# A change to a kernel

A Trainium2 kernel in raw Bass. Each change is traced through the code before it is run; then its result is given, and at the end why.

## The inputs

From the reference program:

~~~python
kernel_name = 'mk_xattn_ffn_d2_seqx_r8_c143a3'
~~~

The reference program's inputs, by name, type and shape:

~~~text
x: float32 [2, 256, 128]
ctx_1024: float32 [2, 512, 128]
mask_BxS2_bf1: bool [2, 512]
L0_xattn_Wq: float32 [128, 128]
L0_xattn_Wk: float32 [128, 128]
L0_xattn_Wv: float32 [128, 128]
L0_xattn_Wo: float32 [128, 128]
L0_xattn_bo: float32 [128]
L0_ffn_W_router: float32 [128, 8]
L0_ffn_b_router: float32 [8]
L0_ffn_W1: float32 [8, 128, 512]
L0_ffn_b1: float32 [8, 512]
L0_ffn_W2: float32 [8, 512, 128]
L0_ffn_b2: float32 [8, 128]
L1_xattn_cos: float32 [512, 32]
L1_xattn_sin: float32 [512, 32]
L1_xattn_ln_lat_g: float32 [128]
L1_xattn_ln_lat_b: float32 [128]
L1_xattn_ln_ctx_g: float32 [128]
L1_xattn_ln_ctx_b: float32 [128]
L1_xattn_Wq: float32 [128, 1024]
L1_xattn_Wkv: float32 [128, 2048]
L1_xattn_Wo: float32 [1024, 128]
L1_xattn_bo: float32 [128]
L1_ffn_weight: float32 [128, 128]
L1_ffn_bias: float32 [128]
~~~

## The kernel

This version passes the check below. Parts that the changes do not touch are left out, as marked.

~~~python
import math
from contextlib import ExitStack
import numpy as np
import concourse.bass as bass
from concourse import mybir
P = 128
B, S, S2, D = 2, 256, 512, 128
T, C = B * S, B * S2
TT, CT = T // P, C // P
QT, KT = S // P, S2 // P
H = 16
DK0 = D // H
DK1 = 64
HALF = DK1 // 2
PAIRS = H // 2
G = H // 4
E, FF, FT = 8, 4 * D, 4
# ... lines 18 to 21 left out
ALL_ROWS = MAX_ROW + NPART
NEG = 1.0e10
# ... lines 24 to 30 stand in the diff
ZROWS = DK0 + 1
MXRING = 6
def build(nc, a, out):
    f32, f32r, bf16, u8 = mybir.dt.float32, mybir.dt.float32r, mybir.dt.bfloat16, mybir.dt.uint8
    ALU, ACT, AX = mybir.AluOpType, mybir.ActivationFunctionType, mybir.AxisListType
    ctx = ExitStack()
    with ctx:
        def sb(name, shape, dt=f32):
            return ctx.enter_context(nc.sbuf_tensor(name, shape, dt))
        def over(name, shape, dt, offset):
            return nc.alloc_sbuf_tensor_at(name, shape, dt, offset=offset)
        def next_at():
            return (nc.sbuf_base + 31) // 32 * 32
        def sem(name):
            return ctx.enter_context(nc.semaphore(name))
# ... lines 46 to 63 stand in the diff
        reg_z = sb("reg_z", [P, 4096])
        kf = reg_z[:, 0:1024]
# ... lines 66 to 70 left out
        kparts1 = reg_z[:, 3200:3200 + 768].bitcast(bf16).rearrange("p (j t) -> p j t", j=NPART)
        reg_y = sb("reg_y", [P, 384])
# ... lines 73 to 89 stand in the diff
        wq1 = ctx_tok[:, :, :].rearrange("p c d -> p (c d)")
        ctxT = sb("ctxT", [P, C])
        x = sb("x", [P, TT, D])
        xb = sb("xb", [P, TT, D])
        xb_flat = xb[:, :, :].rearrange("p t d -> p (t d)")
        y = sb("y", [P, TT, D])
        yT = sb("yT", [P, T])
# ... lines 97 to 108 stand in the diff
        mpart = sb("mpart", [16, NPART, C // 16], bf16)
        small = sb("small", [P, SMALL])
# ... lines 111 to 114 left out
        b2 = sb("b2", [E, D])
# ... lines 116 to 118 left out
        ones = sb("ones", [P, P])
# ... lines 120 to 123 left out
        st = sb("st", [P, CT + TT, 6])
        mv = sb("mv", [P, CT + TT, 2])
        ve = sb("ve", [P, CT + TT])
        rstd = sb("rstd", [P, CT + TT])
        shift = sb("shift", [P, CT])
# ... lines 129 to 132 left out
        rs1 = sb("rs1", [P, 2, S])
# ... lines 134 to 145 left out
        st2 = [ctx.enter_context(nc.psum_tensor(f"st{i}", [P, 1024], f32)) for i in range(2)]
        b4, b5, b6, b7 = (ctx.enter_context(nc.psum_tensor(f"b{i}", [P, 512], f32)) for i in (4, 5, 6, 7))
        bank = [st2[0][:, 0:512], st2[0][:, 512:1024], st2[1][:, 0:512], st2[1][:, 512:1024],
                b4[:, :], b5[:, :], b6[:, :], b7[:, :]]
# ... lines 150 to 162 left out
        tr = sem("tr")
        k0_ps, q0_ps, v0_ps = sem("k0_ps"), sem("q0_ps"), sem("v0_ps")
        q0_f, v0_sb = sem("q0_f"), sem("v0_sb")
# ... lines 166 to 170 left out
        ctx_shift, ctx_normed = sem("ctx_shift"), sem("ctx_normed")
        ctxn = sem("ctxn")
        v1_ps, v1_sb = sem("v1_ps"), sem("v1_sb")
        mx_ps, mx_done = sem("mx_ps"), sem("mx_done")
        misc_ps, misc_done = sem("misc_ps"), sem("misc_done")
# ... lines 176 to 192 stand in the diff
        block = ctx.enter_context(nc.Block())
        order = []
        maxima = [("mx", g // 2, 8 * (g % 2) + 2 * j + t) for g in range(G) for t in range(QT) for j in range(4)]
        maxima += [("mx", q, i) for q in range(B, 2 * B) for i in range(H)]
# ... lines 197 to 203 stand in the diff
            if order[-1] == ("st", H):
                order.append(("mt", 3))
        values_left = list(range(2 * CT))
        v1_bank, v1_after = {}, {}
        bank_user = {6: None, 7: None}
        def next_values(n, at):
            for _ in range(n):
                v = values_left.pop(0)
                v1_bank[v], v1_after[v] = at, bank_user[at]
                bank_user[at] = ("v1", v)
                order.append(("v1", v))
# ... lines 215 to 235 stand in the diff
            next_maxima(1)
            if u > 4 and u % 4 == 3:
                order.append(("pv", u // 4 - 1, 3))
            if u in tail_at:
                order.append(tail_at[u])
# ... lines 241 to 247 stand in the diff
            if n == 0:
                order.append(("b2", 0))
# ... lines 250 to 304 stand in the diff
                sp.dma_start(dst, src).then_inc(s, 16)
# ... lines 306 to 320 left out
            for b in range(B):
# ... lines 322 to 338 left out
                for i in range(NPART):
                    sp.dma_start(Qs[i * STACK:(i + 1) * STACK, b, :, :].rearrange("p h t -> p (h t)"),
                                 q_scr[b, i].rearrange("(d h) t -> d (h t)", h=H)[:, None, :]
                                 .broadcast_to([DK0, NPART, H * S])).then_inc(stack[b], 16)
            for q in range(2 * B):
                b, h0 = q // 2, 8 * (q % 2)
                sp.wait_ge(mt_parts, q + 1)
                for j in range(NPART):
                    sp.dma_start(Qs[MAX_ROW + j:MAX_ROW + j + 1, b, h0:h0 + 8, :].rearrange("j h (t n) -> j (h t) n", t=QT),
                                 maxpart[:, q, j, :]).then_inc(max_rows[q], 16)
# ... lines 349 to 372 stand in the diff
            sp.wait_ge(stored, 16)
        @block.gpsimd
        def _(pool):
            steps = [0]
            def link(ins):
                steps[0] += 1
                ins.then_inc(pool_step, 1)
                pool.wait_ge(pool_step, steps[0])
# ... lines 381 to 431 left out
            for item in order:
# ... lines 433 to 441 left out
                elif kind == "ln1":
                    _, b, i = item
# ... lines 444 to 448 left out
                    nc.gpsimd.tensor_tensor(xb[:, b * QT:(b + 1) * QT, :], x[:, b * QT:(b + 1) * QT, :],
                                            bias1[:, None, :].broadcast_to([P, QT, D]), ALU.add).then_inc(xbias, 1)
                elif kind == "kp":
                    n = item[1]
# ... lines 453 to 471 stand in the diff
                    pool.wait_ge(x_new, 2 * B + b + 1)
                    nc.gpsimd.tensor_tensor(xb[:, b * QT:(b + 1) * QT, :], x[:, b * QT:(b + 1) * QT, :],
                                            bias2[:, None, :].broadcast_to([P, QT, D]), ALU.add).then_inc(xbias, 1)
        @block.scalar
        def _(act):
            def load(dst, src, s):
                act.dma_start(dst, src).then_inc(s, 16)
# ... lines 479 to 493 left out
            for i in range(2):
                act.wait_ge(qz0_ps, i + 1)
                nc.scalar.activation(qz0[:, 2 * i:2 * i + 2, :], bank[6 + i].rearrange("p (g q) -> p g q", g=2), ACT.Identity,
                                     scale=1.0 / math.sqrt(DK0), bias=row[:, 3:4]).then_inc(qz0_sb, 1)
# ... lines 498 to 502 left out
            nc.scalar.activation(qf[:, S:2 * S], bank[7][:, 0:S], ACT.Copy, scale=1.0 / math.sqrt(DK0)).then_inc(q0_f, 1)
# ... lines 504 to 506 left out
            for i in range(2):
                act.wait_ge(v0_ps, i + 1)
                nc.scalar.activation(v0[:, 4 * i:4 * i + 4, :, 0:DK0],
# ... lines 510 to 519 stand in the diff
                nc.scalar.activation(ctxT[:, 512 * i:512 * i + 512], bank[6 + i], ACT.Identity,
                                     scale=lncol[:, 2:3], bias=lncol[:, 3:4]).then_inc(ctxn, 1)
            for item in order:
# ... lines 523 to 525 left out
                elif kind == "st":
# ... lines 527 to 530 left out
                    if u == 1:
                        act.wait_ge(mx_done, UNITS)
# ... lines 533 to 536 left out
                    elif u == 12:
                        load(wk1[:, :, :], a["wk1"].rearrange("p (n c) -> p n c", n=2 * G), in_wk)
# ... lines 539 to 544 stand in the diff
                    if g == 0:
                        act.wait_ge(stack[1], 16 * 2 * NPART)
                    nc.scalar.activation(o0[:, g, :], bank[6][:, 0:S], ACT.Copy).then_inc(o0_sb, 1)
# ... lines 548 to 552 left out
                elif kind == "hid":
                    n = item[1]
                    for f in range(FT):
                        act.wait_ge(h_ps, n * FT + f + 1)
                        if n >= 2:
                            act.wait_ge(y_ps, n - 1)
                        nc.scalar.activation(hT[:, n % 2, f, :], bank[f][:, 0:S], ACT.Relu,
                                             bias=b1[:, n % E, f:f + 1]).then_inc(h_sb, 1)
                elif kind == "l1t":
                    b = item[1]
# ... lines 563 to 591 stand in the diff
            def link(ins):
                steps[0] += 1
                ins.then_inc(dve_step, 1)
                dve.wait_ge(dve_step, steps[0])
# ... lines 596 to 645 left out
            nc.vector.tensor_tensor(kf[:, S2:2 * S2], bank[4], maskb[:, S2:2 * S2], ALU.mult).then_inc(kf_sb, 1)
            mx = 0
            for item in order:
                kind = item[0]
                if kind == "mx":
                    _, q, i = item
                    mx += 1
# ... lines 653 to 662 stand in the diff
                elif kind == "mt":
                    q = item[1]
                    take(item)
                    src = bank[7][0:H, 0:P]
                    dst = maxpart[:, q, :, :]
# ... lines 668 to 678 left out
                elif kind == "t2":
                    b = item[1]
                    take(item)
                    nc.vector.tensor_copy(oT0[:, b * S:(b + 1) * S], bank[7][:, 0:S]).then_inc(misc_done, 1)
                elif kind in ("wo", "w1o"):
                    b = item[1]
                    dve.wait_ge(xbias, 1 if kind == "wo" else 1 + B)
                    take(item)
                    if item == ("w1o", 0):
# ... lines 688 to 694 stand in the diff
                        nc.vector.tensor_tensor(x[:, b * QT:(b + 1) * QT, :],
                                                bank[7][:, 0:S].rearrange("p (t d) -> p t d", t=QT),
                                                xb[:, b * QT:(b + 1) * QT, :], ALU.add).then_inc(misc_done, 1)
                    dve.wait_ge(misc_done, misc[item])
# ... lines 699 to 759 left out
                elif kind == "kp":
                    n = item[1]
# ... lines 762 to 784 stand in the diff
                        norm_apply(y, x if i == 1 else y, b * QT, QT)
                    if i == 1:
                        dve.wait_ge(normed, norm[item])
# ... lines 788 to 807 stand in the diff
                        link(nc.vector.scalar_tensor_tensor(out=qw[:, 0, :], in0=wf[:, :], scalar=sc[:, 4:5],
                                                            in1=qw[:, 1, :], op0=ALU.is_gt, op1=ALU.subtract))
# ... lines 810 to 823 left out
        def _(pe):
            def mm(o, l, r, start=True, stop=True):
                return nc.tensor.matmul(o, l, r, start=start, stop=stop)
            def transposes(src, first, tiles, dst):
                for t in range(tiles):
# ... lines 829 to 834 stand in the diff
                    pe.wait_ge(v1_sb, v1_after[n][1] + 1)
                mm(bank[v1_bank[n]], ctxT[:, (n // 2) * P:(n // 2 + 1) * P],
                   wv1[:, 512 * (n % 2):512 * (n % 2) + 512]).then_inc(v1_ps, 1)
            def free(item):
                if misc[item] > 1:
                    pe.wait_ge(misc_done, misc[item] - 1)
# ... lines 841 to 866 left out
            mm(bank[4], l0w[:, 1, :], ctxT[:, S2:2 * S2]).then_inc(k0_ps, 1)
            pe.wait_ge(yT_sb, 2)
            pe.wait_ge(qz0_sb, 2)
            mm(bank[7][:, 0:S], l0w[:, 0, :], yT[:, S:2 * S]).then_inc(q0_ps, 1)
            mx = 0
            for item in order:
# ... lines 873 to 878 stand in the diff
                    _, q, i = item
                    b, h, t = q // 2, 8 * (q % 2) + i // 2, i % 2
                    mx += 1
                    if b == 0:
# ... lines 883 to 889 left out
                        if mx > MXRING:
                            pe.wait_ge(mx_done, mx - MXRING)
                        mm(bank[mx_bank(mx - 1)], qz0[r:r + ZROWS, h // 4, t * P:(t + 1) * P],
                           kz[r:r + ZROWS, h // 4, :]).then_inc(mx_ps, 1)
                        continue
                    if mx == UNITS + 1:
# ... lines 896 to 902 stand in the diff
                        for c in range(4):
# ... lines 904 to 922 stand in the diff
                    u = item[1]
                    b, h = u // H, u % H
                    if u % 8 == 0:
                        pe.wait_ge(max_rows[u // 8], 16 * NPART)
                    if u == 0:
                        pe.wait_ge(mx_done, UNITS)
# ... lines 929 to 936 left out
                elif kind == "pv":
                    _, g, k = item
# ... lines 939 to 956 left out
                elif kind == "t2":
# ... lines 958 to 961 left out
                    last.then_inc(misc_ps, 1)
                elif kind == "wo":
# ... lines 964 to 966 left out
                    last.then_inc(misc_ps, 1)
# ... lines 968 to 973 stand in the diff
                    pe.wait_ge(in_small, 16)
                    for t in range(QT):
                        last = mm(bank[7][:, t * E:(t + 1) * E], yT[:, (b * QT + t) * P:(b * QT + t + 1) * P], wr[:, :])
                    last.then_inc(misc_ps, 1)
# ... lines 978 to 1015 left out
                elif kind == "kp":
                    n = item[1]
                    b, g = n // G, n % G
                    if n == 0:
                        pe.wait_ge(in_wk, 16)
                        pe.wait_ge(o0_sb, B * G + 1)
                    else:
                        pe.wait_ge(rot_m, n)
                    for part in range(2):
                        last = mm(bank[6 + part], wk1[:, 2 * g + part, :], ctxT[:, b * S2:(b + 1) * S2])
# ... lines 1026 to 1103 stand in the diff
                pe.wait_ge(sc_sb, 2 + b)
# ... lines 1105 to 1114 left out
def kernel(**inputs):
    import concourse.bacc as bacc
    from concourse.bass_utils import run_bass_kernel_spmd
# ... lines 1118 to 1124 stand in the diff
           np.broadcast_to(v["L0_ffn_b_router"].reshape(1, E), (P, E))], axis=1)
    arrays = {
# ... lines 1127 to 1131 left out
        "small": small,
        "lncol": np.stack([v["L1_xattn_ln_" + n] for n in ("lat_g", "lat_b", "ctx_g", "ctx_b")], axis=1),
# ... lines 1134 to 1141 stand in the diff
    aps = {n: nc.dram_tensor("in_" + n, a.shape, mybir.dt.from_np(a.dtype), kind="ExternalInput").ap()
           for n, a in arrays.items()}
# ... lines 1144 to 1147 left out
~~~

## The check

Each version is built for the chip and then run in the instruction-level simulator with its race detector on. The run must end, and the outputs must be finite and agree with the reference within bounds. A version can fail by a data race, a semaphore race, a deadlock, NaN or inf, wrong values, a read of memory that it has not written, or a refusal by the build. The simulator fills memory that was never written with NaN and refuses most reads of bytes that still belong to an earlier tile.

## Change 1, to the kernel above

~~~diff
--- before.py
+++ after.py
@@ -24,7 +24,8 @@
 EPS = 1e-5
 CLIP = 11.0
 RING = 8
-RING1 = 6
+GROUPS = B * G
+WHOLE = PAIRS - 2
 UNITS = B * H
 MAGIC = 1.5 * 2.0 ** 23
 SMALL = 4 * D + E * FT + 2 * E
@@ -46,18 +47,15 @@
         k_scr = nc.dram_tensor("k_scr", (B, DK0, NPART, H, S2), bf16, kind="Internal").ap()
         q_scr = nc.dram_tensor("q_scr", (B, NPART, P, S), bf16, kind="Internal").ap()
         m_scr = nc.dram_tensor("m_scr", (NPART, C), bf16, kind="Internal").ap()
-        reg_k_at = next_at()
         reg_k = sb("reg_k", [P, 8192])
         Ks = reg_k[:, :].bitcast(bf16).rearrange("p (b h t) -> p b h t", b=B, h=H)
-        kst0 = over("kst0", [P, H, S2], f32r, reg_k_at)
+        keys1 = reg_k[:, :].rearrange("p (b g w t) -> p b g w t", b=B, g=G, w=2)
         reg_q = sb("reg_q", [P, 4096])
         Qs = reg_q[:, :].bitcast(bf16).rearrange("p (b h t) -> p b h t", b=B, h=H)
-        rk1 = reg_q[:, :].rearrange("p (g h t) -> p g h t", g=G, h=2)
         wo1 = reg_q[:, 0:PAIRS * D].rearrange("p (a d) -> p a d", a=PAIRS)
         reg_p = sb("reg_p", [P, RING * 1024])
         prob = reg_p[:, :].rearrange("p (r n) -> p r n", r=RING)
         rot = reg_p[:, :].rearrange("p (r h w n) -> p r h w n", r=G, h=2, w=2)
-        kround = reg_p[:, 6144:8192].rearrange("p (r n) -> p r n", r=4)
         qz = reg_p[:, 0:512].rearrange("p (t d) -> p t d", t=TT)
         qzb = reg_p[:, 512:768].bitcast(bf16).rearrange("p (t d) -> p t d", t=TT)
         qzT = reg_p[:, 768:1024].bitcast(bf16)
@@ -73,17 +71,13 @@
         qparts1 = reg_y[:, :].bitcast(bf16).rearrange("p (j t) -> p j t", j=NPART)
         o0 = reg_z[:, 0:2048].rearrange("p (g q) -> p g q", g=B * G)
         hT = reg_z[:, 2048:4096].rearrange("p (r f t) -> p r f t", r=2, f=FT)
-        oT1 = reg_z[:, :].rearrange("p (b a t) -> p b a t", b=B, a=PAIRS)
+        oT1 = reg_z[:, :].rearrange("p (b g w t) -> p b g w t", b=B, g=G, w=2)
         w1_at = next_at()
         w1 = sb("w1", [P, E, FF])
+        pair_sum = over("pair_sum", [P, 2, 4, 2 * S], f32, w1_at)
         w2_at = next_at()
         w2 = sb("w2", [P, E, FT, D])
         wv1 = reg_p[:, 7168:8192]
-        kz = over("kz", [P, G, S2], f32, w1_at)
-        qz0 = over("qz0", [P, G, S], f32, w1_at + 4 * G * S2)
-        wz = over("wz", [P, 2, G, P], f32, w1_at + 4 * G * (S2 + S))
-        zmask = over("zmask", [P, S2], f32, w2_at)
-        kst1 = [over(f"kst1_{i}", [P, H // 2, S2], f32r, at) for i, at in enumerate((w1_at, w2_at))]
         v1 = sb("v1", [P, CT, H * DK1])
         v0 = sb("v0", [P, CT, H, DK0 + 1])
         ctx_tok = sb("ctx_tok", [P, CT, D])
@@ -97,12 +91,14 @@
         l0w = sb("l0w", [P, 4, D])
         wk1_at = next_at()
         wk1 = sb("wk1", [P, 2 * G, P])
-        sums = ctxT[:, :].rearrange("p (r q) -> p r q", r=4)
-        half_sums = v0[:, :, :, :].rearrange("p c h d -> p (c h d)")[:, 0:2 * S].rearrange("p (k q) -> p k q", k=2)
         reg_r_at = next_at()
         reg_r = sb("reg_r", [P, 2 * S2])
         cosT, sinT = reg_r[:, 0:S2], reg_r[:, S2:2 * S2]
-        qq = [over(f"qq{i}", [P, 2, 2 * S], f32r, at) for i, at in enumerate((wk1_at, reg_r_at))]
+        kz = over("kz", [P, G, S2], f32, w1_at)
+        qz0 = over("qz0", [P, G, S], f32, w1_at + 4 * G * S2)
+        wz = over("wz", [P, 2, G, P], f32, w1_at + 4 * G * (S2 + S))
+        zmask = over("zmask", [P, S2], f32, w2_at)
+        qq = [over(f"qq{i}", [P, 2, S], f32, at) for i, at in enumerate((wk1_at, reg_r_at))]
         maskb = sb("maskb", [P, C], u8)
         mask16 = sb("mask16", [16, C // 16], u8)
         mval = sb("mval", [16, 2, C // 16])
@@ -176,17 +172,15 @@
         mt_parts = sem("mt_parts")
         max_rows = [sem(f"max_rows{q}") for q in range(2 * B)]
         st_ps, st_exp = sem("st_ps"), sem("st_exp")
-        clipped, summed = sem("clipped"), sem("summed")
         pv0, o0_sb = sem("pv0"), sem("o0_sb")
         yT_sb = sem("yT_sb")
         rt_lg, rt_ex, rt_w = sem("rt_lg"), sem("rt_ex"), sem("rt_w")
         h_ps, h_sb, y_ps, y_acc = sem("h_ps"), sem("h_sb"), sem("y_ps"), sem("y_acc")
-        rot_m, rkey_sb = sem("rot_m"), sem("rkey_sb")
-        kh_sb, kl_sb = sem("kh_sb"), sem("kl_sb")
-        kst_out = [[sem(f"kst{b}_out{i}") for i in range(2)] for b in range(B)]
+        rot_m, keys1_sb = sem("rot_m"), sem("keys1_sb")
         xbias, x_new = sem("xbias"), sem("x_new")
-        q1_ps, qh_sb, ql_sb = sem("q1_ps"), sem("qh_sb"), sem("ql_sb")
-        pv1, o1_sb = sem("pv1"), sem("o1_sb")
+        q1_ps, q1_sb = sem("q1_ps"), sem("q1_sb")
+        s1_ps, exp1, clipped, halves_added = sem("s1_ps"), sem("exp1"), sem("clipped"), sem("halves_added")
+        sum_ps, rs1_sb, o1_ps, o1_sb = sem("sum_ps"), sem("rs1_sb"), sem("o1_ps"), sem("o1_sb")
         sc_ps, sc_sb = sem("sc_ps"), sem("sc_sb")
         qz_sb, qz_ps, qzT_sb, f_ps, fin = (sem(n) for n in ("qz_sb", "qz_ps", "qzT_sb", "f_ps", "fin"))
         stored = sem("stored")
@@ -197,7 +191,7 @@
         def next_maxima(n):
             for _ in range(min(n, len(maxima))):
                 order.append(maxima.pop(0))
-                if order[-1] == ("mx", 2, 3):
+                if order[-1] == ("mx", 2, 1):
                     order.append(("mt", 1))
                 elif order[-1] == ("mx", 3, 3):
                     order.append(("mt", 2))
@@ -215,21 +209,27 @@
                 at = 13 - at
         for burst in range(2 * G):
             order.extend(maxima.pop(0) for _ in range(4))
-            if burst == 1:
-                order.append(("ctx",))
-            if burst == 4:
-                next_values(1, 6)
+            if burst == 0:
+                order += [("shift",), ("v0",)]
+            elif burst == 1:
+                order.append(("ct", 0))
+            elif burst == 2:
+                order.append(("ct", 1))
+            if burst == 5:
                 mt_after = bank_user[7]
                 order.append(("mt", 0))
                 bank_user[7] = ("mt", 0)
-            elif burst >= 2:
-                next_values(2 if burst < 6 else 3, 7 if burst == 7 else 6)
-        next_values(len(values_left), 6)
+                next_values(2, 6)
+            elif burst >= 3:
+                next_values(2, 6)
+        values_end = bank_user[7]
         tail = [[("t1", b * QT), ("t1", b * QT + 1), ("t2", b), ("wo", b), ("yt", b), ("rt", b), ("wt", b), ("b2", b)]
                 for b in range(B)]
         tail_at = dict(zip((20, 21, 22, 24, 27, 29), tail[0]))
         for u in range(UNITS):
             order.append(("st", u))
+            if values_left and u < 6:
+                order.append(("v1m", values_left.pop(0)))
             next_maxima(1)
             if u > 4 and u % 4:
                 order.append(("pv", u // 4 - 1, u % 4 - 1))
@@ -241,7 +241,7 @@
         order += [("pv", 2 * G - 1, k) for k in range(KT)]
         order += [("hid", 0), ("wt", 0)]
         left = list(tail[1])
-        kp_at = {1: 0, 2: 1, 4: 2, 6: 3, 9: 4, 10: 5, 11: 6, 12: 7}
+        kp_at = {1: 0, 2: 1, 4: 2, 6: 3, 8: 4, 10: 5, 12: 6, 13: 7}
         for n in range(B * E):
             if n + 1 < B * E:
                 order.append(("hid", n + 1))
@@ -250,55 +250,42 @@
             if n in kp_at:
                 order.append(("kp", kp_at[n]))
             order.append(("yy", n))
-            if kp_at.get(n - 1, G) < G:
-                order.append(("ks", kp_at[n - 1]))
             if n < E:
                 order.append(left.pop(0))
             if E - 1 <= n < E + 2:
                 order.append(("ln1", 0, n - E + 1))
             if n == E + 2:
                 order.append(("l1t", 0))
-            if n >= B * E - 2:
-                order.append(("q1", n - B * E + 2))
-        for n in range(UNITS // 2):
-            for e in range(2):
-                order.append(("s1", 2 * n + e))
-                if n == 0 and e == 0:
-                    order.append(("ln1", 1, 0))
-            if n + 2 < UNITS // 2:
-                order.append(("q1", n + 2))
-            if n < 2:
-                order.append(("ln1", 1, n + 1))
+            if n == B * E - 2:
+                order.append(("q1", 0))
+        for n in range(GROUPS):
+            order.append(("s1", n, 0))
+            if n < 3:
+                order.append(("ln1", 1, n))
+            if n + 1 < GROUPS:
+                order.append(("q1", n + 1))
+            if n:
+                order.append(("su", n - 1))
+            order.append(("s1", n, 1))
             if n:
                 order.append(("o1", n - 1))
-            if n < G:
-                order.append(("ks", G + n))
             if n == 2:
                 order.append(("l1t", 1))
-            if n == PAIRS + 2:
+            if n == G + 1:
                 order.append(("w1o", 0))
-        order += [("w1p", 0, 3), ("o1", UNITS // 2 - 1), ("w1p", 3, PAIRS - 1), ("w1o", 1)]
+        order += [("su", GROUPS - 1), ("w1p",), ("o1", GROUPS - 1), ("w1o", 1)]
         misc = {}
         norm = {}
         for item in order:
-            if item[0] in ("mt", "t1", "t2", "wo", "yt", "rt", "wt", "b2", "kp", "l1t", "w1o"):
+            if item[0] in ("mt", "v1m", "t1", "t2", "wo", "yt", "rt", "wt", "b2", "kp", "l1t", "w1o"):
                 misc[item] = len(misc) + 1
             if item[0] in ("wo", "w1o") or item[0] == "ln1" and item[2]:
                 norm[item] = 3 + len(norm)
         def mx_bank(n):
             return n % MXRING if n < UNITS else 4 + n % 2
-        def key_parts(i):
-            if i < G:
-                return rot[:, i, :, 1, :], rot[:, i, :, 0, :]
-            i -= G
-            return kround[:, 2 * (i % 2):2 * (i % 2) + 2, :], rk1[:, i // 2 * 2:i // 2 * 2 + 2, i % 2, :]
-        def stacked(b, h):
-            return kst0[:, h, :] if b == 0 else kst1[h // (H // 2)][:, h % (H // 2), :]
-        def stacked_half(b, g, j, part, half):
-            r = part * DK1 + half * HALF
-            if b == 0:
-                return kst0[r:r + HALF, 4 * g + j:4 * g + j + 5:4, :].bitcast(f32)
-            return kst1[g // 2][r:r + HALF, j:j + 5:4, :].bitcast(f32)
+        def pair_probs(n, half, pair):
+            first = 4 * (n % 2) + 2 * pair
+            return prob[:, first:first + 2, half * 2 * S:(half + 1) * 2 * S]
         @block.sync
         def _(sp):
             def load(dst, src, s):
@@ -349,24 +336,6 @@
             sp.wait_ge(tr, 4)
             sp.dma_start(wq1, a["wq1"]).then_inc(in_wq, 16)
             sp.wait_ge(st_ps, UNITS)
-            for i in range(G // 2):
-                sp.wait_ge(kl_sb, 2 * i + 2)
-                for half in range(2):
-                    for part in range(2):
-                        for j in range(4):
-                            sp.dma_start(stacked_half(0, 2 * i, j, part, half),
-                                         rot[HALF * j:HALF * (j + 1), 2 * i:2 * i + 2, half, 1 - part, :]
-                                         ).then_inc(kst_out[0][i], 16)
-            sp.wait_ge(h_ps, B * E * FT)
-            sp.wait_ge(y_ps, B * E)
-            for i in range(G):
-                sp.wait_ge(kl_sb, G + i + 1)
-                for part in range(2):
-                    for j in range(4):
-                        sp.dma_start(stacked_half(1, i // 2 * 2, j, part, i % 2),
-                                     key_parts(G + i)[part][HALF * j:HALF * (j + 1), :, :]).then_inc(kst_out[1][i % 2], 16)
-            for i in range(2):
-                sp.wait_ge(kst_out[1][i], 16 * 8)
             sp.dma_start(wo1, a["wo1"]).then_inc(in_wo, 16)
             sp.wait_ge(fin, 1)
             sp.dma_start(out, qz[:, :, :]).then_inc(stored, 16)
@@ -453,19 +422,8 @@
                     pool.wait_ge(rot_m, n + 1)
                     for half, op in ((0, ALU.subtract), (1, ALU.add)):
                         src = rot[:, n % G, half, :, :]
-                        dst = src[:, 0, :] if n < G else rk1[:, n - G, half, :]
-                        nc.gpsimd.tensor_tensor(dst, src[:, 0, :], src[:, 1, :], op).then_inc(rkey_sb, 1)
-                elif kind == "s1":
-                    u = item[1]
-                    pool.wait_ge(clipped, u + 1)
-                    if u:
-                        pool.wait_ge(summed, u)
-                    p4 = prob[:, u % RING1, :].rearrange("p (k q) -> p k q", k=KT)
-                    link(nc.gpsimd.tensor_tensor(half_sums, p4[:, 0:2, :], p4[:, 2:4, :], ALU.add))
-                    if u >= 4:
-                        pool.wait_ge(pv1, (u - 4) // 2 + 1)
-                    nc.gpsimd.tensor_tensor(sums[:, u % 4, :], half_sums[:, 0, :], half_sums[:, 1, :],
-                                            ALU.add).then_inc(summed, 1)
+                        nc.gpsimd.tensor_tensor(keys1[:, n // G, n % G, half, :], src[:, 0, :], src[:, 1, :],
+                                                op).then_inc(keys1_sb, 1)
                 elif kind == "w1o":
                     b = item[1]
                     power(QT)
@@ -510,10 +468,11 @@
                                      bank[6 + i].rearrange("p (c h d) -> p c h d", c=4, h=H),
                                      ACT.Copy).then_inc(v0_sb, 1)
             act.wait_ge(ctx_shift, 1)
-            for c in range(CT):
-                last = nc.scalar.activation(ctx_tok[:, c, :], ctx_tok[:, c, :], ACT.Identity, scale=rstd[:, c:c + 1],
-                                            bias=shift[:, c:c + 1])
-            last.then_inc(ctx_normed, 1)
+            for i in range(2):
+                for c in range(4 * i, 4 * i + 4):
+                    last = nc.scalar.activation(ctx_tok[:, c, :], ctx_tok[:, c, :], ACT.Identity, scale=rstd[:, c:c + 1],
+                                                bias=shift[:, c:c + 1])
+                last.then_inc(ctx_normed, 1)
             act.wait_ge(in_cols, 16)
             for i in range(2):
                 act.wait_ge(tr, 3 + i)
@@ -539,6 +498,11 @@
                     elif u == 16:
                         load(reg_r[:, :], a["rope"], in_rope)
                     nc.scalar.activation(prob[:, u % RING, :], st2[u % 2][:, :], ACT.Exp).then_inc(st_exp, 1)
+                elif kind == "v1m":
+                    n = item[1]
+                    act.wait_ge(misc_ps, misc[item])
+                    nc.scalar.activation(v1[:, n // 2, 512 * (n % 2):512 * (n % 2) + 512], bank[7],
+                                         ACT.Copy).then_inc(misc_done, 1)
                 elif kind == "pv" and item[2] == KT - 1:
                     g = item[1]
                     act.wait_ge(pv0, g + 1)
@@ -563,29 +527,24 @@
                     act.wait_ge(misc_ps, misc[item])
                     nc.scalar.activation(yT[:, b * S:(b + 1) * S], bank[7][:, 0:S], ACT.Identity,
                                          scale=lncol[:, 0:1], bias=lncol[:, 1:2]).then_inc(misc_done, 1)
-                elif kind == "ks":
-                    i = item[1]
-                    act.wait_ge(rkey_sb, 2 * i + 2 if i < G else 2 * B * G)
-                    if i >= G + 2:
-                        act.wait_ge(kst_out[1][i % 2], 16 * 8)
-                    rounded, rest = key_parts(i)
-                    nc.scalar.activation(rounded.bitcast(f32r), rest, ACT.Copy).then_inc(kh_sb, 1)
                 elif kind == "q1":
                     n = item[1]
                     act.wait_ge(q1_ps, n + 1)
                     if n >= 2:
-                        act.wait_ge(st_ps, UNITS + 2 * n - 2)
-                    nc.scalar.activation(qq[n % 2][:, 0, :], bank[6], ACT.Copy).then_inc(qh_sb, 1)
+                        act.wait_ge(s1_ps, 2 * n - 2)
+                    nc.scalar.activation(qq[n % 2][:, :, :], bank[7].rearrange("p (w q) -> p w q", w=2),
+                                         ACT.Copy).then_inc(q1_sb, 1)
                 elif kind == "s1":
-                    u = item[1]
-                    act.wait_ge(st_ps, UNITS + u + 1)
-                    if u >= RING1:
-                        act.wait_ge(pv1, (u - RING1) // 2 + 1)
-                        act.wait_ge(summed, u - RING1 + 1)
-                    elif u == 0:
-                        act.wait_ge(rkey_sb, 2 * B * G)
-                    nc.scalar.activation(prob[:, u % RING1, :], st2[u % 2][:, :], ACT.Exp,
-                                         scale=DK1 ** -0.5).then_inc(st_exp, 1)
+                    _, n, half = item
+                    act.wait_ge(s1_ps, 2 * n + half + 1)
+                    if n >= 2:
+                        act.wait_ge(halves_added, 2 * (n - 1))
+                        act.wait_ge(o1_ps, n - 1)
+                    elif n == 0:
+                        act.wait_ge(keys1_sb, 2 * GROUPS)
+                    for pair in range(2):
+                        nc.scalar.activation(pair_probs(n, half, pair), st2[pair][:, :].rearrange("p (h n) -> p h n", h=2),
+                                             ACT.Exp, scale=DK1 ** -0.5).then_inc(exp1, 1)
         @block.vector
         def _(dve):
             steps = [0]
@@ -653,10 +612,10 @@
                     dve.wait_ge(mx_ps, mx)
                     nc.vector.tensor_reduce(nmax[:, q, i:i + 1], bank[mx_bank(mx - 1)], AX.X, ALU.max,
                                             negate=True).then_inc(mx_done, 1)
-                    if mx == UNITS:
-                        dve.wait_ge(v1_sb, 2 * CT)
-                        nc.vector.memset(bank[6], 0.0).then_inc(o0_sb, 1)
-                elif kind == "ctx":
+                elif kind == "st" and item[1] == 1:
+                    dve.wait_ge(v1_sb, len(v1_bank))
+                    nc.vector.memset(bank[6], 0.0).then_inc(o0_sb, 1)
+                elif kind == "shift":
                     dve.wait_ge(pow_done, 3)
                     nc.vector.scalar_tensor_tensor(out=shift[:, :], in0=mv[:, 0:CT, 0], scalar=-1.0, in1=rstd[:, 0:CT],
                                                    op0=ALU.mult, op1=ALU.mult).then_inc(ctx_shift, 1)
@@ -688,7 +647,7 @@
                         nc.vector.tensor_scalar_mul(sc[:, 2:3], bank[7][:, S:S + 1], 1.0 / (D * D))
                     if item == ("w1o", 1):
                         for t in range(QT):
-                            last = nc.vector.tensor_tensor(x[:, b * QT + t, :], bank[7 - t][:, 0:D], xb[:, b * QT + t, :],
+                            last = nc.vector.tensor_tensor(x[:, b * QT + t, :], bank[t][:, 0:D], xb[:, b * QT + t, :],
                                                            ALU.add)
                         last.then_inc(misc_done, 1)
                     else:
@@ -762,23 +721,13 @@
                     if n == 0:
                         dve.wait_ge(in_rope, 16)
                     if n >= G:
-                        dve.wait_ge(kst_out[0][(n - G) // 2], 16 * 16)
+                        dve.wait_ge(keys1_sb, 2 * (n - G + 1))
                     r = rot[:, n % G, :, :, :]
                     take(item)
                     nc.vector.tensor_tensor(r[:, 0, 1, :], bank[7], sinT, ALU.mult)
                     nc.vector.tensor_tensor(r[:, 1, 0, :], bank[7], cosT, ALU.mult).then_inc(misc_done, 1)
                     nc.vector.tensor_tensor(r[:, 0, 0, :], bank[6], cosT, ALU.mult)
                     nc.vector.tensor_tensor(r[:, 1, 1, :], bank[6], sinT, ALU.mult).then_inc(rot_m, 1)
-                elif kind == "ks":
-                    i = item[1]
-                    dve.wait_ge(kh_sb, i + 1)
-                    rounded, rest = key_parts(i)
-                    nc.vector.tensor_tensor(rest, rest, rounded, ALU.subtract).then_inc(kl_sb, 1)
-                elif kind == "q1":
-                    n = item[1]
-                    dve.wait_ge(qh_sb, n + 1)
-                    nc.vector.tensor_tensor(qq[n % 2][:, 1, :], bank[6], qq[n % 2][:, 0, :].bitcast(f32),
-                                            ALU.subtract).then_inc(ql_sb, 1)
                 elif kind == "ln1":
                     _, b, i = item
                     if i:
@@ -788,20 +737,32 @@
                     if i < 2:
                         norm_stats(y if i else x, b * QT, QT)
                 elif kind == "s1":
-                    u = item[1]
-                    dve.wait_ge(st_exp, UNITS + u + 1)
-                    nc.vector.tensor_scalar(prob[:, u % RING1, :], prob[:, u % RING1, :], math.exp(-CLIP),
-                                            math.exp(CLIP), ALU.max, ALU.min).then_inc(clipped, 1)
+                    _, n, half = item
+                    for pair in range(2):
+                        dve.wait_ge(exp1, 4 * n + 2 * half + pair + 1)
+                        p2 = pair_probs(n, half, pair)
+                        nc.vector.tensor_scalar(p2, p2, math.exp(-CLIP), math.exp(CLIP), ALU.max, ALU.min).then_inc(clipped, 1)
+                    if half and n < GROUPS - 1:
+                        if n >= 2:
+                            dve.wait_ge(sum_ps, n - 1)
+                        for pair in range(2):
+                            dve.wait_ge(clipped, 4 * n + 2 + pair + 1)
+                            nc.vector.tensor_tensor(pair_sum[:, n % 2, 2 * pair:2 * pair + 2, :], pair_probs(n, 0, pair),
+                                                    pair_probs(n, 1, pair), ALU.add).then_inc(halves_added, 1)
+                elif kind == "su":
+                    n = item[1]
+                    dve.wait_ge(sum_ps, n + 1)
+                    nc.vector.reciprocal(rs1[:, n % 2, :], bank[6][:, 0:S]).then_inc(rs1_sb, 1)
                 elif kind == "o1":
                     n = item[1]
-                    dve.wait_ge(pv1, n + 1)
-                    link(nc.vector.reciprocal(rs1[:, n % 2, :], bank[4 + n % 2][:, S:2 * S]))
-                    nc.vector.tensor_tensor(oT1[:, n // PAIRS, n % PAIRS, :],
-                                            bank[4 + n % 2][:, 0:S], rs1[:, n % 2, :], ALU.mult).then_inc(o1_sb, 1)
-                    if n == 3:
+                    dve.wait_ge(o1_ps, n + 1)
+                    dve.wait_ge(rs1_sb, n + 1)
+                    nc.vector.tensor_tensor(oT1[:, n // G, n % G, :, :], bank[4 + n % 2].rearrange("p (w q) -> p w q", w=2),
+                                            rs1[:, n % 2, None, :].broadcast_to([P, 2, S]), ALU.mult).then_inc(o1_sb, 1)
+                    if n == 1:
                         nc.vector.tensor_reduce(sc[:, 1:2], wf[:, :], AX.X, ALU.add,
                                                 apply_absolute_value=True).then_inc(sc_sb, 1)
-                    elif n == UNITS // 2 - 1:
+                    elif n == GROUPS - 1:
                         nc.vector.tensor_scalar_mul(sc[:, 4:5], sc[:, 2:3], 0.5)
                         link(nc.vector.tensor_scalar_mul(sc[:, 5:6], sc[:, 2:3], -0.5))
                         link(nc.vector.tensor_scalar(qw[:, 1, :], wf[:, :], sc[:, 5:6], None, ALU.is_lt))
@@ -829,6 +790,10 @@
                     last = nc.tensor.transpose(dst[:, t * P:(t + 1) * P], src[:, first + t, :], ident[:, :])
                 return last
             def values(n):
+                if n == 0:
+                    pe.wait_ge(in_wv, 16)
+                if n < 2:
+                    pe.wait_ge(ctxn, n + 1)
                 if v1_after[n] == ("mt", 0):
                     pe.wait_ge(misc_done, misc["mt", 0])
                 elif v1_after[n]:
@@ -873,6 +838,7 @@
                 kind = item[0]
                 if item in misc:
                     free(item)
+                    last_misc = misc[item]
                 if kind == "v1":
                     values(item[1])
                 elif kind == "mx":
@@ -896,7 +862,7 @@
                         pe.wait_ge(stack[b], 16 * 2 * NPART)
                     pe.wait_ge(mx_done, mx - 2)
                     mm(bank[mx_bank(mx - 1)], Qs[0:MAX_ROW, b, h, t * P:(t + 1) * P], Ks[0:MAX_ROW, b, h, :]).then_inc(mx_ps, 1)
-                elif kind == "ctx":
+                elif kind == "v0":
                     pe.wait_ge(in_w0v, 16)
                     for i in range(2):
                         pe.wait_ge(yT_sb if i == 0 else q0_f, 2)
@@ -904,19 +870,24 @@
                             ct = 4 * i + c
                             last = mm(bank[6 + i][:, c * D:(c + 1) * D], ctxT[:, ct * P:(ct + 1) * P], l0w[:, 2, :])
                         last.then_inc(v0_ps, 1)
-                    pe.wait_ge(ctx_normed, 1)
-                    for i in range(2):
-                        pe.wait_ge(v0_sb, i + 1)
-                        transposes(ctx_tok, 4 * i, 4, bank[6 + i]).then_inc(tr, 1)
-                    pe.wait_ge(in_wv, 16)
-                    pe.wait_ge(ctxn, 2)
+                elif kind == "ct":
+                    i = item[1]
+                    pe.wait_ge(ctx_normed, i + 1)
+                    pe.wait_ge(v0_sb, i + 1)
+                    transposes(ctx_tok, 4 * i, 4, bank[6 + i]).then_inc(tr, 1)
+                elif kind == "v1m":
+                    n = item[1]
+                    if n == len(v1_bank):
+                        pe.wait_ge(v1_sb, n)
+                    mm(bank[7], ctxT[:, (n // 2) * P:(n // 2 + 1) * P],
+                       wv1[:, 512 * (n % 2):512 * (n % 2) + 512]).then_inc(misc_ps, 1)
                 elif kind == "mt":
                     q = item[1]
                     pe.wait_ge(mx_done, (q + 1) * H)
                     if q == 0:
                         pe.wait_ge(v1_sb, mt_after[1] + 1)
                     elif q == 1:
-                        pe.wait_ge(v1_sb, 2 * CT)
+                        pe.wait_ge(v1_sb, values_end[1] + 1)
                     nc.tensor.transpose(bank[7][0:H, 0:P], nmax[:, q, :],
                                         ident[:, :]).then_inc(misc_ps, 1)
                 elif kind == "st":
@@ -968,6 +939,8 @@
                 elif kind in ("yt", "l1t"):
                     b = item[1]
                     pe.wait_ge(normed, norm[("wo", b) if kind == "yt" else ("ln1", b, 2)])
+                    if item == ("l1t", 1):
+                        pe.wait_ge(q1_sb, queries_out)
                     transposes(y, b * QT, QT, bank[7]).then_inc(misc_ps, 1)
                 elif kind == "rt":
                     b = item[1]
@@ -1026,78 +999,90 @@
                     last.then_inc(misc_ps, 1)
                 elif kind == "q1":
                     n = item[1]
-                    b, p = n // PAIRS, n % PAIRS
-                    if p == 0:
-                        pe.wait_ge(misc_done, misc[("l1t", b)])
+                    b, g = n // G, n % G
+                    if g == 0:
                         pe.wait_ge(in_wq, 16)
                     if n:
-                        pe.wait_ge(ql_sb, n)
+                        pe.wait_ge(q1_sb, n)
                     else:
-                        pe.wait_ge(rot_m, B * G)
-                    for e in range(2):
-                        for twice in range(2):
-                            w = (2 * p + e) * DK1
-                            last = mm(bank[6][twice * DK1:(twice + 1) * DK1, e * S:(e + 1) * S], wq1[:, w:w + DK1],
-                                      yT[:, b * S:(b + 1) * S])
+                        pe.wait_ge(rot_m, GROUPS)
+                    pe.wait_ge(misc_done, last_misc)
+                    for part in range(2):
+                        last = mm(bank[7][:, part * S:(part + 1) * S], wq1[:, (2 * g + part) * P:(2 * g + part + 1) * P],
+                                  yT[:, b * S:(b + 1) * S])
                     last.then_inc(q1_ps, 1)
+                    queries_out = n + 1
                 elif kind == "s1":
-                    u = item[1]
-                    b, h = u // H, u % H
-                    if u % 2 == 0:
-                        pe.wait_ge(ql_sb, u // 2 + 1)
-                    if u == 0:
+                    _, n, half = item
+                    b, g = n // G, n % G
+                    if half == 0:
+                        pe.wait_ge(q1_sb, n + 1)
+                        pe.wait_ge(keys1_sb, 2 * (n + 1))
+                    if n == 0 and half == 0:
                         pe.wait_ge(h_sb, B * E * FT)
-                    if h == 0:
-                        for i in range(2):
-                            pe.wait_ge(kst_out[b][i], 16 * 16)
-                    if u >= 2:
-                        pe.wait_ge(st_exp, UNITS + u - 1)
-                    for k in range(KT):
+                    else:
+                        pe.wait_ge(exp1, 4 * n + 2 * half)
+                    for k in (2 * half, 2 * half + 1):
                         for part in range(2):
-                            last = mm(st2[u % 2][:, k * S:(k + 1) * S], stacked(b, h)[:, k * P:(k + 1) * P],
-                                      qq[u // 2 % 2][:, part, (h % 2) * S:(h % 2 + 1) * S], start=(part == 0), stop=(part == 1))
-                    last.then_inc(st_ps, 1)
+                            for j in range(4):
+                                r = 32 * j
+                                last = mm(bank[j][:, k % 2 * S:(k % 2 + 1) * S],
+                                          keys1[r:r + 32, b, g, part, k * P:(k + 1) * P], qq[n % 2][r:r + 32, part, :],
+                                          start=(part == 0), stop=(part == 1))
+                    last.then_inc(s1_ps, 1)
+                elif kind == "su":
+                    n = item[1]
+                    if n < GROUPS - 1:
+                        pe.wait_ge(halves_added, 2 * (n + 1))
+                    else:
+                        pe.wait_ge(clipped, 4 * n + 4)
+                    if n:
+                        pe.wait_ge(rs1_sb, n)
+                    else:
+                        pe.wait_ge(rot_m, GROUPS)
+                    terms = KT // 2 if n < GROUPS - 1 else KT
+                    for k in range(terms):
+                        for j in range(4):
+                            p = pair_sum[:, n % 2, j, :] if n < GROUPS - 1 else prob[:, 4 * (n % 2) + j, :]
+                            last = mm(bank[6][32 * j:32 * j + 32, 0:S], ones[:, 0:32],
+                                      p[:, k * S:(k + 1) * S], start=(k == 0), stop=(k == terms - 1))
+                    last.then_inc(sum_ps, 1)
                 elif kind == "o1":
                     n = item[1]
-                    b, p = n // PAIRS, n % PAIRS
-                    pe.wait_ge(clipped, 2 * n + 2)
+                    b, g = n // G, n % G
+                    pe.wait_ge(clipped, 4 * n + 4)
                     if n >= 2:
                         pe.wait_ge(o1_sb, n - 1)
                     elif n == 0:
                         pe.wait_ge(y_acc, B * E)
-                    dst = bank[4 + n % 2]
-                    for k in range(KT):
-                        for e in range(2):
-                            h = 2 * p + e
-                            mm(dst[64 * e:64 * e + 64, 0:S], v1[:, b * KT + k, h * DK1:(h + 1) * DK1],
-                               prob[:, (2 * n + e) % RING1, k * S:(k + 1) * S], start=(k == 0), stop=(k == KT - 1))
-                    pe.wait_ge(summed, 2 * n + 2)
-                    for e in range(2):
-                        last = mm(dst[64 * e:64 * e + 64, S:2 * S], ones[:, 0:64], sums[:, (2 * n + e) % 4, :])
-                    last.then_inc(pv1, 1)
+                    for part in range(2):
+                        for k in range(KT):
+                            for j in range(4):
+                                w = (4 * g + j) * DK1 + part * HALF
+                                last = mm(bank[4 + n % 2][32 * j:32 * j + 32, part * S:(part + 1) * S],
+                                          v1[:, b * KT + k, w:w + HALF], prob[:, 4 * (n % 2) + j, k * S:(k + 1) * S],
+                                          start=(k == 0), stop=(k == KT - 1))
+                    last.then_inc(o1_ps, 1)
                 elif kind == "w1p":
-                    pe.wait_ge(misc_done, misc[("w1o", 1)] - 1)
-                    pe.wait_ge(ql_sb, UNITS // 2)
-                    pe.wait_ge(o1_sb, PAIRS + item[2])
+                    pe.wait_ge(exp1, 4 * GROUPS)
+                    pe.wait_ge(o1_sb, GROUPS - 1)
                     for t in range(QT):
-                        for p in range(item[1], item[2]):
-                            mm(bank[7 - t][:, 0:D], oT1[:, 1, p, t * P:(t + 1) * P], wo1[:, p, :],
-                               start=(p == 0), stop=False)
+                        for a in range(WHOLE):
+                            mm(bank[t][:, 0:D], oT1[:, 1, a // 2, a % 2, t * P:(t + 1) * P], wo1[:, a, :],
+                               start=(a == 0), stop=False)
                 elif kind == "w1o":
                     b = item[1]
                     if b == 0:
                         pe.wait_ge(in_wo, 16)
+                        pe.wait_ge(q1_sb, queries_out)
                         pe.wait_ge(sc_sb, 1)
                         mm(bank[7][:, S:S + 1], ones[:, :], sc[:, 1:2])
-                    pe.wait_ge(o1_sb, PAIRS * (b + 1))
+                    pe.wait_ge(o1_sb, G * (b + 1))
                     for t in range(QT):
-                        if b == 1:
-                            p = PAIRS - 1
-                            last = mm(bank[7 - t][:, 0:D], oT1[:, b, p, t * P:(t + 1) * P], wo1[:, p, :], start=False)
-                            continue
-                        for p in range(PAIRS):
-                            last = mm(bank[7][:, t * D:(t + 1) * D], oT1[:, b, p, t * P:(t + 1) * P], wo1[:, p, :],
-                                      start=(p == 0), stop=(p == PAIRS - 1))
+                        for a in range(WHOLE if b else 0, PAIRS):
+                            dst = bank[t][:, 0:D] if b else bank[7][:, t * D:(t + 1) * D]
+                            last = mm(dst, oT1[:, b, a // 2, a % 2, t * P:(t + 1) * P], wo1[:, a, :],
+                                      start=(a == 0), stop=(a == PAIRS - 1))
                     last.then_inc(misc_ps, 1)
             pe.wait_ge(misc_done, len(misc))
             for b in range(B):
@@ -1118,7 +1103,9 @@
     v = {n: np.asarray(a) for n, a in inputs.items()}
     dh = np.arange(D).reshape(H, DK0).T.reshape(-1)
     wkv = v["L1_xattn_Wkv"]
-    wk = wkv[:, :H * DK1].reshape(D, G, 4, 2, 32).transpose(0, 1, 3, 2, 4).reshape(D, H * DK1)
+    wk, wq1 = (w.reshape(D, G, 4, 2, HALF).transpose(0, 1, 3, 2, 4).reshape(D, H * DK1)
+               for w in (wkv[:, :H * DK1], v["L1_xattn_Wq"]))
+    wo1 = v["L1_xattn_Wo"].reshape(G, 4, 2, HALF, D).transpose(1, 3, 0, 2, 4).reshape(P, PAIRS, D)
     small = np.concatenate(
         [np.broadcast_to(v[n].reshape(1, D), (P, D)) for n in ("L0_xattn_bo", "L1_xattn_bo", "L1_ffn_bias")]
         + [v["L1_ffn_weight"].T, v["L0_ffn_b1"].reshape(E, FT, P).transpose(2, 0, 1).reshape(P, E * FT), v["L0_ffn_W_router"],
@@ -1134,8 +1121,7 @@
         "w1": v["L0_ffn_W1"].transpose(1, 0, 2), "w2": v["L0_ffn_W2"].reshape(E, FT, P, D).transpose(2, 0, 1, 3),
         "b2": v["L0_ffn_b2"],
         "rope": np.concatenate([np.concatenate([v["L1_xattn_" + n].T] * 4, axis=0) for n in ("cos", "sin")], axis=1),
-        "wq1": v["L1_xattn_Wq"], "wk1": wk, "wv1": wkv[:, H * DK1:],
-        "wo1": v["L1_xattn_Wo"].reshape(PAIRS, P, D).transpose(1, 0, 2),
+        "wq1": wq1, "wk1": wk, "wv1": wkv[:, H * DK1:], "wo1": wo1,
     }
     arrays = {n: np.ascontiguousarray(a) for n, a in arrays.items()}
     nc = bacc.Bacc("TRN2", target_bir_lowering=False, num_devices=1)
~~~

### Trace

1. The diff in order.
 - Constants: `GROUPS`=8, `WHOLE`=6; `RING1` goes.
 - Buffers: `keys1` views `reg_k`; `pair_sum` lies over `w1`; `oT1` is reshaped; `qq` becomes two f32 [P,2,256]; the `kst`, `rk1`, `sums` views go.
 - Semaphores: `keys1_sb`, `q1_sb`, `s1_ps`, `exp1`, `halves_added`, `sum_ps`, `rs1_sb`, `o1_ps` come in.
 - Order: "ctx" splits into "shift", "v0", "ct"; six values become "v1m" on bank 7; layer 1 runs in 8 groups of four heads.
 - SP loses the stacking DMAs. Pool writes `keys1`. ACT normalises in halves and does "v1m", "q1", "s1". DVE clips and adds halves. PE gets 32-row score tiles (banks 0-3), sums in bank 6, outputs in banks 4/5, query projections in bank 7.
 - Host: `wq1`, `wo1` permuted.

2. Values order. Bursts 3 to 7 each call `next_values(2, 6)`: v0..v9 alternate banks 6, 7. At burst 5 `mt_after` is ("v1",3), and v5 is after ("mt",0). So `v1_bank` has 10 entries, `values_end` is ("v1",9), and v10..v15 become "v1m" at u=0..5. Each u calls `next_maxima(1)` twice, so ("mx",2,1) and ("mt",1) fall in u=0, after v1m 10. Can bank 7 collide? v1m 10 waits `v1_sb`≥10 and, through `free`, mt 0; mt 1 waits v1m 10's `misc_done`. All bank 7 uses form one chain.

3. Is `wv1` (`reg_p` columns 7168-8191, ring slot 7) overwritten too soon? The exp of u=7 is the first to write slot 7, after `st_ps` of a matmul behind v1m 15 on PE. Matmuls complete in program order by the Trainium skill's tensor engine page, so the last read is over.

4. Context start-up. PE "v0" writes banks 6/7 after `yT_sb` and `q0_f`; "ct" i waits `ctx_normed`≥i+1 and `v0_sb`≥i+1. ACT reaches both before its `tr` waits. DVE gives `ctx_shift` after burst 0 with `pow_done`≥3, whose producer is in left-out lines. Values 0 and 1 wait `ctxn` 1 and 2, so bank 6 and 7 are evacuated and both `ctxT` halves exist before v2. No cycle appears.

5. The memset of bank 6 moves to ("st",1) on DVE and waits `v1_sb`≥10. The first "pv" is at u=5. DVE passes mt 1 before it, which needs PE, ACT and Pool items already past. It still gives `o0_sb` one increment, so PE's `B * G + 1` keeps its meaning.

6. Keys. Pool waits `rot_m` n+1 and writes `keys1[:, n // G, n % G, half, :]`: 2·4·2·512 = 8192 floats, the size of `reg_k`. Could Ks still be read? PE kp 0 follows all "st" and "mx"; `rot_m` follows it, so Ks is dead. DVE kp 4 waits `keys1_sb`≥2 and kp 7 waits 8: the old rot slot was read by both Pool instructions. The first layer-1 exp waits 16 before `prob` overwrites `rot`.

7. q1 0 stands at n=14 after kp 7 (n=13), waits `rot_m` 8 and `misc_done` of kp 7, then fills bank 7 from `wq1` columns up to 256. `qq[0]` covers `wk1`, whose last PE reader is earlier; `qq[1]` covers the rope, whose DVE readers ended by `rot_m` 8. ACT at n=2 waits `s1_ps`≥2, that is, both halves of group 0. l1t 1 comes with `queries_out`=4 and waits `q1_sb`≥4; q1 4 waits l1t 1's `misc_done`, so `yT` for b=1 is there. w1o 0 waits `q1_sb`≥7. Bank 7 stays exclusive.

8. Scores. Head j uses rows 32j and `bank[j]`. The Trainium skill's PSUM page says different row tiles may not hit one bank together; each tile has its own bank here. Part 0 starts, part 1 accumulates, and the next k starts only after. s1(0,0) waits `h_sb` 64; s1(0,1) waits `exp1`≥2; s1(7,1) waits 30: both exps cover all four banks. Slot and column map: head j in slot 4(n%2)+j, k at k·256, matching `pair_probs`.

9. Ring reuse. ACT at n=2 waits `halves_added`≥2 and `o1_ps`≥1; at n=7, 12 and 6, i.e. group 5 fully added and consumed. DVE's addition waits `clipped` 4n+3 and 4n+4, which include half 0. Is `pair_sum` safe over `w1`? 2·4·512 = 4096 floats equals `w1`; the last hid matmul precedes s1 on PE, and exp1 follows s1. At n=2 DVE waits `sum_ps`≥1, so slot 0 is read. Group 7 skips the addition, and su 7 waits `clipped`≥32 and reads four k from `prob`.

10. Sums and outputs. su n waits `rs1_sb`≥n before rewriting bank 6; su 0 waits `rot_m` 8. Column tiles at 32j are different quadrants, so interleaved start flags do not clear each other by the Trainium skill's PSUM page. o1 0 waits `y_acc` 16, later ones `o1_sb` n-1. DVE o1 waits `rs1_sb`≥n+1 for its own reciprocal. oT1 is 4096 floats over `o0` and `hT`, both dead behind `o1_ps`.

11. Is there a cycle in a middle trip? For n=3 PE runs s1(3,0), q1 4, su 2, s1(3,1), o1 2. s1(3,0) needs `exp1` 12; ACT s1(3,0) needs o1 1, issued in trip 2; su 2 needs `halves_added` 6 from DVE s1(2,1); DVE su 2 precedes its s1(3,1). Every need points backwards.

12. Output projection. w1p waits `exp1` 32, so banks 0 and 1 are free, and `o1_sb` 7, covering a<6 of b=1. w1o 1 continues a=6,7 with start false; nothing between touches banks 0/1. DVE reads `bank[t]`. The SP load of `wo1` waits `st_ps` 32, after all Qs readers, and PE waits `in_wo` at w1o 0.

13. Values. `wk`, `wq1` share the permutation (g, part, j, 32); `keys1` half 0 is cos·first − sin·second, half 1 the sum, matching parts. `wo1` transposes to (j, d, g, part), matching partition 32j+d and a=2g+part. Reciprocals are per j on 32 rows, right for both parts.

14. No fault was found. The riskiest new access is ACT's overwrite of a `prob` slot after DVE and PE both read it; `act.wait_ge(halves_added, 2 * (n - 1))` and `act.wait_ge(o1_ps, n - 1)` close it. What remains is left-out lines and builder checks. The forecast is a pass.

Verdict before the run: it passes the check (chance of passing: 86 in 100).

### Result

The version passed the check. It also gave the right result on a Trainium2 chip.

## Why change 1 passed

A near version failed with a data race:

~~~text
PsumBankConflict: PSUM bank conflict (core 0): PE WRITE(b7) and the earlier Activation READ(b7) both use PSUM bank 7, partitions 0-31, and nothing orders them: the earlier instruction is Activation instruction #25 and engine PE is only synchronized with Activation instructions through #24.
Prior Instruction I-313 : ACT Activation wait:S[tr]>=4 out=[dt.float32@ctxT_set+512:[[1024, 128], [1, 512]]] in=[dt.float32@b7_set:[[512, 128], [1, 512]], dt.float32@lncol_set+3:[[4, 128], [1, 1]], dt.float32@lncol_set+2:[[4, 128], [1, 1]], 0] func=ActivationFunctionType.Identity  update:S[ctxn]++1
[cut]
~~~

From that version to this one:

~~~diff
--- before.py
+++ after.py
@@ -793,6 +793,6 @@
                 if n == 0:
                     pe.wait_ge(in_wv, 16)
-                if n % 8 == 0:
-                    pe.wait_ge(ctxn, n // 8 + 1)
+                if n < 2:
+                    pe.wait_ge(ctxn, n + 1)
                 if v1_after[n] == ("mt", 0):
                     pe.wait_ge(misc_done, misc["mt", 0])
@@ -878,4 +878,6 @@
                 elif kind == "v1m":
                     n = item[1]
+                    if n == len(v1_bank):
+                        pe.wait_ge(v1_sb, n)
                     mm(bank[7], ctxT[:, (n // 2) * P:(n // 2 + 1) * P],
                        wv1[:, 512 * (n % 2):512 * (n % 2) + 512]).then_inc(misc_ps, 1)
~~~

The easiest place to break is bank 7 in the context start-up. `("ct", 1)` transposes into bank 7, and Activation then evacuates it into the second half of `ctxT` with `then_inc(ctxn, 1)`. Value 1 is the next PE write to bank 7: `next_values(2, 6)` gives value 0 bank 6 and value 1 bank 7. Both have no earlier value to wait for in `v1_after`. The passing code closes this with `if n < 2:` and `pe.wait_ge(ctxn, n + 1)`, so value 1 waits for `ctxn` 2.

The near version waited at `n % 8 == 0` only. Value 0 waited for `ctxn` 1 and value 1 for nothing, so PE knew Activation only through #24, likely the bank 6 evacuation. The message names Activation #25, which reads b7, updates `ctxn` and writes `ctxT_set+512`. The PE writer is cut; it is likely value 1.

The second added wait, `pe.wait_ge(v1_sb, n)` at value 10, guards bank 7 again: value 9 also sits there, and `free` reaches back only to `("mt", 0)`. Its removal alone is not run.

The deciding rule comes from the message and the PSUM page: two engines on one bank and quadrant must be ordered. The page reports such overlap as an error on trn2.

The trace in hindsight. The forecast was right. Step 4 decided it with "Values 0 and 1 wait `ctxn` 1 and 2", the wait the near version lacks for value 1; step 2 covered the other added line with "v1m 10 waits `v1_sb`≥10". The simulator pass settles, for the checker, the doubts left open about builder checks, the producer of `pow_done` in left-out lines, and other left-out waits. The right result on the chip was reported separately. Step 14 named the `prob` slot reuse as the riskiest access; that account holds, but the near version's run shows that the bank 7 hand-over broke first.

To carry over. When one wait for a whole phase is split into per-half counts, list for each PSUM bank its first new writer and check that this writer waits for the evacuation of that very bank, as value 1 must for bank 7. Do the same where a bank passes from one semaphore's chain to another's, as from `v1_sb` to `misc_done`.
